# A change to a kernel

A Trainium2 kernel in raw Bass. Each change is traced through the code before it is run; then its result is given, and at the end why.

## The inputs

From the reference program:

~~~python
kernel_name = 'mk_decoder_postln_d1_seqx_r4_5c2a32'
~~~

The reference program's inputs, by name, type and shape:

~~~text
x: float32 [16, 112, 256]
ctx_2048: float32 [16, 375, 512]
mask_BxS2_if0: int32 [16, 375]
L0_attn_W_in: float32 [1024, 256]
L0_attn_conv_w: float32 [512, 4]
L0_attn_conv_b: float32 [512]
L0_attn_log_dt: float32 [512]
L0_attn_log_A_real: float32 [512, 8]
L0_attn_A_imag: float32 [512, 8]
L0_attn_C_re: float32 [512, 8]
L0_attn_C_im: float32 [512, 8]
L0_attn_D: float32 [512]
L0_attn_W_out: float32 [256, 512]
L0_xattn_W_in: float32 [256, 256]
L0_xattn_b_in: float32 [256]
L0_xattn_g_res: float32 [256]
L0_xattn_g_init: float32 [512]
L0_ffn_Wr: float32 [8, 256]
L0_ffn_br: float32 [8]
L0_ffn_W1: float32 [8, 1024, 256]
L0_ffn_b1: float32 [8, 1024]
L0_ffn_W2: float32 [8, 256, 1024]
L0_ffn_b2: float32 [8, 256]
~~~

## The kernel

This version passes the check below. Parts that the changes do not touch are left out, as marked.

~~~python
from contextlib import ExitStack
import math
import numpy as np
import concourse.bass as bass
from concourse import mybir
F32 = mybir.dt.float32
BF16 = mybir.dt.bfloat16
I32 = mybir.dt.int32
ALU = mybir.AluOpType
ACT = mybir.ActivationFunctionType
AX_X = mybir.AxisListType.X
NB, L, D = 16, 112, 256
H, MODES, TAPS = 512, 8, 4
C, PATCHES = 512, 375
NE, FF = 8, 1024
T = NB * L
P = 128
HT = H // P
DT = D // P
FT = FF // P
NC = 4
CB = NB // NC
CW = CB * L
NFFT = 2 * L
PT, PP = 3, 125
LO, LA = 16, L // 16
TILES = (T - NE) // P + NE
TPE = -(-T // P)
EPS = 1e-5
LOGP = -0.001
DECAY = -math.log(-math.expm1(LOGP))
BCOEF = math.exp(LOGP)
MAGIC = 1.5 * 2.0 ** 23
TWO_PI_HI = 6.28125
TWO_PI_LO = 2 * math.pi - TWO_PI_HI
PI_BELOW = 3.1415925
PAST = 1.0e4
def constant_columns():
    t = np.arange(L)
    parts = {}
    def put(name, a):
        full = np.zeros((P, a.shape[1]), np.float32)
        full[:a.shape[0]] = a
        parts[name] = full
    put("ident", np.eye(P))
    put("iota", np.tile(np.arange(P), (P, 1)))
    put("part", np.arange(P)[:, None])
    lags = list(LO * np.arange(LA)) + list(range(LO)) + [0.5]
    put("lags", np.tile(np.array(lags), (P, 1)))
    put("m_half", np.full((P, 1), -0.5))
    put("eps", np.full((P, 1), EPS))
    angle = 2 * np.pi * np.outer(t, t) / NFFT
    cos, sin = np.cos(angle), np.sin(angle)
    nyquist = (-1.0) ** t
# ... lines 55 to 70 left out
    put("seq_first_mT", np.tile(np.arange(NB) * L - T, (P, 1)))
    put("expert_m8", np.tile(np.arange(NE) - NE, (P, NB)))
    not_first = np.ones((NE, NB))
    not_first[:, 0] = 0
    put("seq_reset", np.tile(not_first.ravel(), (P, 1)))
    put("tile_from", np.tile(P * np.arange(TPE), (P, NE)))
    put("tile_no", np.tile(np.arange(TILES).repeat(NE), (P, 1)))
# ... lines 78 to 81 left out
    return at, np.concatenate(list(parts.values()), axis=1)
def need(engine, semaphore, value):
    if not (isinstance(value, int) and value <= 0):
        engine.wait_ge(semaphore, value)
def decoder_layer(nc, ins, out):
    at, _ = constant_columns()
    n_const = max(b for _, b in at.values())
    NLAG = LA + LO + 1
    with ExitStack() as ctx:
        def sb(name, shape, dt=F32):
            return ctx.enter_context(nc.sbuf_tensor(name, shape, dt))
        def sem(name):
            return ctx.enter_context(nc.semaphore(name))
        x2_rows = nc.dram_tensor("x2_rows", (T + 1, D), F32, kind="Internal").ap()
        ps = ctx.enter_context(nc.psum_tensor("ps", [P, 8, 512], F32))
        class Region:
            def __init__(self, tensor, words):
                self.tensor, self.words, self.used = tensor, words, 0
            def cut(self, words, rows=P):
                self.used += words
                assert self.used <= self.words, (self.used, self.words)
                return self.tensor[0:rows, self.used - words:self.used]
        consts = sb("consts", [P, n_const])
        n_early = at["eps"][1]
        def const(name, rows=P):
            a, b = at[name]
            return consts[0:rows, a:b]
# ... lines 109 to 112 left out
        w_x = sb("w_x", [P, DT, D])
        g_res = sb("g_res", [P, DT])
        w_r = sb("w_r", [P, DT, NE])
        b_r = sb("b_r", [L, NE])
        g_init = sb("g_init", [L, D])
# ... lines 118 to 168 left out
        plug = shared[0:L, 0:T]
        decay = shared[0:L + 1, 0:T]
        b2 = shared[:, :].rearrange("p (e d) -> p e d", e=NE)
        N_B = 10176
        stage_b = sb("stage_b", [P, N_B])
        r = Region(stage_b, N_B)
        def two(words, rows=P):
            return r.cut(2 * words, rows).rearrange("p (r n) -> p r n", r=2)
        prod = r.cut(4 * H, L).rearrange("p (s h) -> p s h", s=4)
        y_spec = r.cut(2 * H, L).rearrange("p (s h) -> p s h", s=2)
        z_act, gated = two(HT * L), two(HT * L)
        x_res, x1, x2_sum, x2, ctx_sb = two(D, L), two(D, L), two(D, L), two(D, L), two(C, L)
        late = r.used
        x1_pre = r.cut(D, L)
        x1_t, x2_t = two(DT * L), two(DT * L)
        u = two(D, L + 1)
        decay_b = two(L, L + 1)
        ctx_sq = r.cut(C // 2, L).bitcast(BF16)
        small_b = r.cut(80, L)
        bn = [small_b[:, 0:6], small_b[:, 6:12]]
        mv = [[small_b[:, 12 + 4 * n + 2 * q:14 + 4 * n + 2 * q] for q in range(2)] for n in range(2)]
        nr = [[small_b[:, 20 + 8 * n + 4 * q:24 + 8 * n + 4 * q] for q in range(2)] for n in range(2)]
        cs = [small_b[:, 36 + 4 * q:40 + 4 * q] for q in range(2)]
        rr = [small_b[:, 44 + 4 * q:48 + 4 * q] for q in range(2)]
        r = Region(stage_b, N_B)
        run = stage_b[0:L, late:late + T]
        r = Region(stage_b, N_B)
# ... lines 196 to 217 left out
        f_bn, f_mv, f_nr = r.cut(6), two(2), two(2)
# ... lines 219 to 225 left out
        b_step, ends_ps, ends_sb, hits_set, count_ps = (
            sem(s) for s in ("b_step", "ends_ps", "ends_sb", "hits_set", "count_ps"))
        run_set, plug_set, plug_scan, plug_ready, fall_step, decay_set, decay_kept = (
            sem(s) for s in ("run_set", "plug_set", "plug_scan", "plug_ready", "fall_step", "decay_set",
                             "decay_kept"))
# ... lines 231 to 236 left out
            sem(s) for s in ("dft_ps", "prod_set", "y_set", "z_ps", "z_set", "idft_ps", "gate_set", "out_ps"))
        x_loaded = [sem(f"x_loaded{q}") for q in range(2)]
        c_loaded = [sem(f"c_loaded{q}") for q in range(2)]
        pre_set, bn1_set, mv1_set, nr1_step, r1_set, x1_set = (
            sem(s) for s in ("pre_set", "bn1_set", "mv1_set", "nr1_step", "r1_set", "x1_set"))
        sq_set, cs_step, cs_set, u_set = (sem(s) for s in ("sq_set", "cs_step", "cs_set", "u_set"))
        x1t_ps, x1t_set, cross_ps, sum1_set, sum2_set = (
            sem(s) for s in ("x1t_ps", "x1t_set", "cross_ps", "sum1_set", "sum2_set"))
        bn2_set, mv2_set, nr2_step, r2_set, x2_set = (
            sem(s) for s in ("bn2_set", "mv2_set", "nr2_step", "r2_set", "x2_set"))
        x2_stored = [sem(f"x2_stored{q}") for q in range(2)]
        x2t_ps, x2t_set, logit_ps, logit_set = (
            sem(s) for s in ("x2t_ps", "x2t_set", "logit_ps", "logit_set"))
# ... lines 250 to 257 left out
        fb_set, fs_set, fbn_set, fmv_set, fn_step, fr_set, y_done = (
            sem(s) for s in ("fb_set", "fs_set", "fbn_set", "fmv_set", "fn_step", "fr_set", "y_done"))
        index_set, g_index_set = sem("index_set"), sem("g_index_set")
        PRO, EPI = 6, 4
        F_PRO, F_UNROLL = 4, 4
        F_AHEAD = 3
        def b_steps(engine, step):
            for s in range(PRO):
                step(s // 2, s % 2)
            with engine.Fori(PRO // 2, NB // 2) as pair:
                for q in range(2):
                    step(pair, q)
            for s in range(NB, NB + EPI):
                step(s // 2, s % 2)
        def seq(pair, q, lag):
            par, half = (q - lag) % 2, pair + (q - lag) // 2
            b = 2 * half + par
            if isinstance(b, int) and not 0 <= b < NB:
                return None, par, half
            return b, par, half
        def f_steps(engine, step, finish=None):
            groups = (TPE + 2 - F_PRO) // F_UNROLL
            for s in range(F_PRO):
# ... lines 281 to 286 left out
                def end(tiles):
                    for n in range(s, tiles + 2):
                        step(n // F_UNROLL, n % F_UNROLL, tiles)
                    if finish:
                        finish(tiles)
# ... lines 292 to 300 left out
        def tile_of(group, q, lag, tiles):
            place, g = (q - lag) % F_UNROLL, group + (q - lag) // F_UNROLL
            i = F_UNROLL * g + place
            if isinstance(i, int) and not 0 <= i < tiles:
                return None, place, g
            return i, place, g
        def apart(engine, *waits):
            waits = [(s, v if isinstance(v, int) else engine.snap(v)) for s, v in waits]
            if not all(isinstance(v, int) for _, v in waits):
                engine.wait_ge(loaded["consts"], 16)
            for s, v in waits:
                need(engine, s, v)
        K_PHASE = 7
        block = ctx.enter_context(nc.Block())
        @block.sync
        def _(sp):
# ... lines 317 to 319 left out
            def load_hid(c):
                sp.dma_start(hid_t[:, :, c * CW:(c + 1) * CW], ins["x_t"][:, :, c * CW:(c + 1) * CW])\
                  .then_inc(hid_loaded[c], 16)
# ... lines 323 to 340 left out
            def step(pair, q):
                b, par, half = seq(pair, q, 4)
                if b is not None:
                    sp.wait_ge(x2_set, b + 1)
                    sp.dma_start(x2_rows[bass.ds(b * L, L), :], x2[:, par, :]).then_inc(x2_stored[par], 16)
                b, par, half = seq(pair, q, 1)
                if b is not None:
                    sp.wait_ge(dft_ps, b + 1)
                    sp.dma_start(w2_flat[:, bass.ds(b * H, H)], w2_pieces[:, bass.ds(b * H, H)])\
                      .then_inc(loaded["w2"], 16)
                b, par, half = seq(pair, q, 0)
                if b is None:
                    return
                need(sp, u_set, b - 1)
                sp.dma_start(ctx_sb[:, par, :], ins["ctx"][b, :, :]).then_inc(c_loaded[par], 16)
                need(sp, pre_set, b - 1)
                sp.dma_start(x_res[:, par, :], ins["x"][b, :, :]).then_inc(x_loaded[par], 16)
                if isinstance(b, int) and b == 0:
                    sp.wait_ge(spec_set, HT)
                    sp.wait_ge(xt_ps, HT * NC)
                    sp.wait_ge(loaded["pad"], 16)
                if not isinstance(b, int):
                    sp.wait_ge(decay_set, 1)
                sp.dma_start(w1[:, half, par, :], ins["w1"][:, half, par, :]).then_inc(loaded["w1"], 16)
            b_steps(sp, step)
            sp.wait_ge(out_ps, NB)
            sp.wait_ge(gate_set, NB)
            sp.wait_ge(cross_ps, NB)
            sp.dma_start(shared[:, :], ins["b2"].to_broadcast([P, NE * D])).then_inc(loaded["b2"], 16)
            for e in range(NE // 2, NE):
                if e == NE - 1:
# ... lines 372 to 374 left out
        def _(pool):
            g = nc.gpsimd
            g.memset(ones16[:, :], 1.0).then_inc(ones_set, 1)
            g.memset(pad_row, 0.0).then_inc(pad_set, 1)
            pool.wait_ge(loaded["consts_early"], 16)
            g.tensor_copy(pick, ident[0:LA, 0:LA].unsqueeze(2).to_broadcast([LA, LA, L])).then_inc(pick_set, 1)
            done = 0
            def link(ins_):
                nonlocal done
                done += 1
                ins_.then_inc(k_pool, 1)
                pool.wait_ge(k_pool, done)
            def mul(o, a, b):
                link(g.tensor_tensor(o, a, b, ALU.mult))
            def add(o, a, b):
                link(g.tensor_tensor(o, a, b, ALU.add))
            def sub(o, a, b):
                link(g.tensor_tensor(o, a, b, ALU.subtract))
            def scale(o, a, m, c=0.0):
                link(g.tensor_scalar(o, a, m, c, ALU.mult, ALU.add))
            a_re, a_im, c_re, c_im = (ssm[:, n, :] for n in range(4))
            K = [km[:, n, :] for n in range(24)]
# ... lines 397 to 468 left out
                        modes_c[:, h], modes_a[:, h, a].unsqueeze(1).to_broadcast([P, LO, 2 * MODES]), ALU.mult)
                last.then_inc(k_prod_set, 1)
            m_half = const("m_half", L)
            def rsqrt(o, a, tmp_, chain, count):
                g.tensor_tensor(tmp_, a, const("eps", a.shape[0]), ALU.add).then_inc(chain, 1)
                pool.wait_ge(chain, count + 1)
                return g.tensor_tensor(o, tmp_, m_half[0:o.shape[0]], ALU.pow)
            pool.wait_ge(loaded["consts"], 16)
            g.tensor_copy(tri16[:, :], const("earlier", L)).then_inc(tri_set, 1)
            g.tensor_copy(iota16[:, :], const("iota", L)).then_inc(tri_set, 1)
            def step(pair, q):
                b, par, half = seq(pair, q, 1)
                if b is not None:
                    pool.wait_ge(sq_set, b + 1)
                    need(pool, u_set, b - 1)
                    g.tensor_tensor(cs[par][:, 1:2], cs[par][:, 0:1], const("eps", L), ALU.add).then_inc(cs_step, 1)
                    pool.wait_ge(cs_step, b + 1)
                    g.tensor_tensor(rr[par][:, 0:1], cs[par][:, 1:2], m_half, ALU.pow).then_inc(cs_set, 1)
                b, par, half = seq(pair, q, 0)
                if b is not None:
                    pool.wait_ge(prod_set, b + 1)
                    need(pool, idft_ps, b)
                    g.tensor_tensor(y_spec[:, 0, :], prod[:, 0, :], prod[:, 1, :], ALU.subtract)
                    g.tensor_tensor(y_spec[:, 1, :], prod[:, 2, :], prod[:, 3, :], ALU.add).then_inc(y_set, 1)
                b, par, half = seq(pair, q, 2)
                if b is not None:
                    pool.wait_ge(mv1_set, b + 1)
                    need(pool, x1_set, b - 1)
                    need(pool, sum1_set, b - 1)
                    n_ = nr[0][par]
                    rsqrt(n_[:, 1:2], mv[0][par][:, 1:2], n_[:, 0:1], nr1_step, 5 * b).then_inc(nr1_step, 1)
                    pool.wait_ge(nr1_step, 5 * b + 2)
                    g.tensor_tensor(n_[:, 2:3], mv[0][par][:, 1:2], n_[:, 1:2], ALU.mult).then_inc(nr1_step, 1)
                    pool.wait_ge(nr1_step, 5 * b + 3)
                    g.tensor_tensor(n_[:, 2:3], n_[:, 2:3], n_[:, 1:2], ALU.mult).then_inc(nr1_step, 1)
                    pool.wait_ge(nr1_step, 5 * b + 4)
                    rsqrt(n_[:, 3:4], n_[:, 2:3], n_[:, 0:1], nr1_step, 5 * b + 4).then_inc(r1_set, 1)
                b, par, half = seq(pair, q, 3)
                if b is not None:
                    pool.wait_ge(mv2_set, b + 1)
                    need(pool, x2_set, b - 1)
                    rsqrt(nr[1][par][:, 1:2], mv[1][par][:, 1:2], nr[1][par][:, 0:1], nr2_step, b)\
                        .then_inc(r2_set, 1)
            b_steps(pool, step)
            pool.wait_ge(in_tile_set, 1)
            g.tensor_tensor(token_parts[:, :, 0, :], in_tile,
# ... lines 515 to 518 left out
            def take_index(i, place):
                g.tensor_copy(g_index[:, place, :], token_of[:, bass.ds(i, 1)]).then_inc(g_index_set, 1)
            def gather(place, index):
                g.indirect_dma_start(rows[:, place, :], None, x2_rows, bass.IndirectOffsetOnAxis(
                    ap=index, axis=0)).then_inc(rows_loaded[place], 16)
# ... lines 524 to 527 left out
            def f_step(group, q, tiles=TILES):
# ... lines 529 to 537 left out
                if ahead is not None:
                    pool.wait_ge(g_index_set, ahead - F_AHEAD + 1)
                if i is not None:
                    g.tensor_tensor(f_nr[:, par, 0:1], f_mv[:, par, 1:2], const("eps"), ALU.add).then_inc(fn_step, 1)
                if ahead is not None:
                    gather(a_place, g_index[:, a_place, :])
                if i is not None:
                    pool.wait_ge(fn_step, i + 1)
                    g.tensor_tensor(f_nr[:, par, 1:2], f_nr[:, par, 0:1], m_half_f, ALU.pow).then_inc(fr_set, 1)
                    apart(pool, (y_done, i + 1))
                    g.tensor_copy(f_index[:, par, :], token_of[:, bass.ds(i, 1)]).then_inc(index_set, 1)
                    apart(pool, (index_set, i + 1))
                    g.indirect_dma_start(out, bass.IndirectOffsetOnAxis(
                        ap=f_index[:, par, :], axis=0), y_row[:, par, :], None,
                        bounds_check=last_token, oob_is_err=False).then_inc(rows_out[place], 16)
            def finish(tiles):
                for i in range(tiles + 1, min(tiles + F_AHEAD, TILES)):
                    pool.wait_ge(rows_loaded[i % 4], 16 * (i // 4 + 1))
                for place in range(4):
                    pool.wait_ge(rows_out[place], 16 * len(range(place, tiles, 4)))
            f_steps(pool, f_step, finish)
        @block.scalar
        def _(act):
# ... lines 561 to 570 left out
            def a_step(c, h):
                unit = HT * c + h
                par = h % 2
                act.wait_ge(in_ps, unit + 1)
                need(act, act_x, unit - 1)
                a.activation(conv_acc[:, par, :], ps[:, h, 0:CW], ACT.Copy, scale=conv_w[:, h, TAPS - 1:TAPS])\
                 .then_inc(acc_set, 1)
            def a_silu(unit, h):
                par = h % 2
                act.wait_ge(conv_done, unit + 1)
                need(act, xt_ps, unit - 1)
                a.activation(conv_x[:, par, :], conv_acc[:, par, :], ACT.Silu, bias=conv_b[:, h:h + 1])\
                 .then_inc(act_x, 1)
            def a_move(c, h):
                unit = HT * c + h
                act.wait_ge(xt_ps, unit + 1)
                a.activation(x_time[:, bass.ds(CB * c, CB), h * P:(h + 1) * P],
                             ps[0:L, 4 + h % 2, :].rearrange("p (b h) -> p b h", b=CB), ACT.Copy)\
                 .then_inc(xt_set, 1)
            def a_unit(c, h):
                before = (c, h - 1) if h else (c - 1, HT - 1)
                if not (isinstance(c, int) and before[0] < 0):
                    a_silu(HT * c + h - 1, (h - 1) % HT)
                if not (isinstance(c, int) and (c, h) == (NC - 1, HT - 1)):
                    a_step(*((c, h + 1) if h < HT - 1 else (c + 1, 0)))
                before2 = (c, h - 2) if h >= 2 else (c - 1, h + HT - 2)
                if not (isinstance(c, int) and before2[0] < 0):
                    a_move(*before2)
# ... lines 599 to 620 left out
            for h in range(HT):
                tile = slice(h * P, (h + 1) * P)
                act.wait_ge(kern_ps, h + 1)
                a.activation(kern_t[:, tile], ps[0:L, 4, tile], ACT.Copy).then_inc(kern_sb, 1)
                act.wait_ge(spec_ps, h + 1)
                a.activation(spec[:, :, tile], ps[0:L, 5:8, tile], ACT.Copy).then_inc(spec_set, 1)
            def step(pair, q):
                b, par, half = seq(pair, q, 1)
                if b is not None:
                    act.wait_ge(c_loaded[par], 16 * (half + 1))
                    need(act, cs_set, b - 1)
                    need(act, sq_set, b)
                    a.activation(ctx_sq, ctx_sb[:, par, :], ACT.Square, scale=C ** -0.5, accum_out=cs[par][:, 0:1])\
                     .then_inc(sq_set, 1)
                b, par, half = seq(pair, q, 2)
                if b is not None:
                    act.wait_ge(decay_set, 1)
                    need(act, cross_ps, b - 1)
                    a.activation(decay_b[:, par, :], decay[:, bass.ds(b * L, L)], ACT.Copy).then_inc(decay_kept, 1)
                b, par, half = seq(pair, q, 0)
                if b is not None:
                    act.wait_ge(z_ps, b + 1)
                    need(act, gate_set, b - 1)
                    a.activation(z_act[:, par, :], ps[:, 2, 0:HT * L], ACT.Silu).then_inc(z_set, 1)
                b, par, half = seq(pair, q, 3)
                if b is not None:
                    act.wait_ge(x1t_ps, b + 1)
                    need(act, cross_ps, b - 1)
                    a.activation(x1_t[:, par, :], ps[:, 5, 0:DT * L], ACT.Copy).then_inc(x1t_set, 1)
                b, par, half = seq(pair, q, 4)
                if b is not None:
                    act.wait_ge(x2t_ps, b + 1)
                    need(act, logit_ps, b - 1)
                    a.activation(x2_t[:, par, :], ps[:, 7, 0:DT * L], ACT.Copy).then_inc(x2t_set, 1)
                if isinstance(pair, int) and (pair, q) == (0, 0):
                    act.wait_ge(plug_ready, 2)
                    a.activation(fall, fall, ACT.Exp, scale=-DECAY).then_inc(fall_step, 1)
# ... lines 658 to 673 left out
            def move_rows(i, place):
                par = place % 2
                act.wait_ge(rt_ps, i + 1)
                need(act, ht_ps, i - 1)
                a.activation(rows_t[:, par, :], ps[:, 6, 0:D], ACT.Copy).then_inc(rt_set, 1)
# ... lines 679 to 684 left out
        def _(dve):
# ... lines 686 to 703 left out
            def phase(ins_):
                nonlocal done
                done += 1
                ins_.then_inc(k_phase, 1)
                dve.wait_ge(k_phase, done)
# ... lines 709 to 771 left out
            dve.wait_ge(plug_ready, 1)
            v.tensor_scalar(fall, plug, const("part", L), 0.0, ALU.subtract, ALU.max).then_inc(plug_ready, 1)
            dve.wait_ge(loaded["consts"], 16)
            def normalize(o, src, m, rs):
                return v.tensor_scalar(o, src, m, rs, ALU.subtract, ALU.mult)
            def step(pair, q):
                b, par, half = seq(pair, q, 3)
                if b is not None:
                    dve.wait_ge(r1_set, b + 1)
                    need(dve, x1t_ps, b - 1)
                    need(dve, sum1_set, b - 1)
                    normalize(x1[:, par, :], x1_pre, mv[0][par][:, 0:1], nr[0][par][:, 1:2]).then_inc(x1_set, 1)
                b, par, half = seq(pair, q, 0)
                if b is not None:
                    dve.wait_ge(dft_ps, b + 1)
                    dve.wait_ge(spec_set, HT)
                    need(dve, y_set, b)
                    for n, (x_part, k_part) in enumerate(((0, 0), (1, 1), (0, 1), (1, 2))):
                        last = v.tensor_tensor(prod[:, n, :], ps[0:L, x_part, :], spec[:, k_part, :], ALU.mult)
                    last.then_inc(prod_set, 1)
                b, par, half = seq(pair, q, 4)
                if b is not None:
                    dve.wait_ge(r2_set, b + 1)
                    need(dve, x2t_ps, b - 1)
                    need(dve, x2_stored[par], 16 * half)
                    normalize(x2[:, par, :], x2_sum[:, par, :], mv[1][par][:, 0:1], nr[1][par][:, 1:2])\
                        .then_inc(x2_set, 1)
                b, par, half = seq(pair, q, 2)
                if b is not None:
                    dve.wait_ge(cs_set, b + 1)
                    dve.wait_ge(b_step, 6 + DT + 1)
                    need(dve, cross_ps, b - 1)
                    v.scalar_tensor_tensor(u[0:L, par, :], ctx_sb[:, par, 0:D], rr[par][:, 0:1], g_init[:, :],
                                           ALU.mult, ALU.mult).then_inc(u_set, 1)
                b, par, half = seq(pair, q, 1)
                if b is not None:
                    dve.wait_ge(idft_ps, b + 1)
# ... lines 809 to 813 left out
                if b is not None:
                    dve.wait_ge(out_ps, b + 1)
                    dve.wait_ge(x_loaded[par], 16 * (half + 1))
                    need(dve, x1_set, b)
                    v.tensor_tensor(x1_pre, ps[0:L, 4, 0:D], x_res[:, par, :], ALU.add).then_inc(pre_set, 1)
                    dve.wait_ge(pre_set, b + 1)
                    v.bn_stats(bn[0], x1_pre).then_inc(bn1_set, 1)
                    apart(dve, (bn1_set, b + 1), (r1_set, b - 1))
                    v.bn_aggr(mv[0][par], bn[0]).then_inc(mv1_set, 1)
                b, par, half = seq(pair, q, 3)
                if b is not None:
                    dve.wait_ge(cross_ps, b + 1)
                    dve.wait_ge(x1_set, b + 1)
                    need(dve, x2_set, b - 1)
                    s2 = x2_sum[:, par, :]
                    v.scalar_tensor_tensor(s2, ps[0:L, 6, 0:D], nr[0][par][:, 3:4], x1[:, par, :],
                                           ALU.mult, ALU.add).then_inc(sum1_set, 1)
                    dve.wait_ge(sum1_set, b + 1)
                    v.tensor_tensor(s2, s2, ps[0:L, 6, D:2 * D], ALU.add).then_inc(sum2_set, 1)
                    dve.wait_ge(sum2_set, b + 1)
                    v.bn_stats(bn[1], s2).then_inc(bn2_set, 1)
                    apart(dve, (bn2_set, b + 1), (r2_set, b - 1))
                    v.bn_aggr(mv[1][par], bn[1]).then_inc(mv2_set, 1)
                b, par, half = seq(pair, q, 4)
                if b is not None:
# ... lines 839 to 841 left out
                if isinstance(pair, int) and (pair, q) == (0, 0):
                    dve.wait_ge(loaded["small"], 16 * 9)
                    for k in range(DT):
                        v.tensor_scalar(w_x[:, k, :], w_x[:, k, :], g_res[:, k:k + 1], None, ALU.mult).then_inc(b_step, 1)
                    v.tensor_scalar(g_init[:, :], g_init[:, :], BCOEF, None, ALU.mult).then_inc(b_step, 1)
                if isinstance(pair, int) and (pair, q) == (0, 1):
                    dve.wait_ge(fall_step, 1)
# ... lines 849 to 852 left out
            def link(ins_):
                nonlocal done
                done += 1
                ins_.then_inc(r_step, 1)
                dve.wait_ge(r_step, done)
# ... lines 858 to 916 left out
            def take_w1(i, place):
                e = dve.value_load(tile_expert[0:1, bass.ds(i, 1)], min_val=0, max_val=NE - 1)
                need(dve, ht_ps, i - 1)
                v.tensor_copy(w1_now[place % 2], w1[:, e, :, :]).then_inc(w1_now_set, 1)
# ... lines 921 to 950 left out
        def _(pe):
# ... lines 952 to 958 left out
            def a_in(c, h):
                unit = HT * c + h
                need(pe, conv_done, unit - HT + 1)
                for k in range(DT):
                    last_ = m.matmul(ps[:, h, 0:CW], w_in[:, k, h * P:(h + 1) * P],
                                     hid_t[:, k, bass.ds(c * CW, CW)], start=(k == 0), stop=(k == DT - 1))
                last_.then_inc(in_ps, 1)
            def a_turn(unit, h):
                pe.wait_ge(act_x, unit + 1)
                need(pe, xt_set, unit - 1)
                for b in range(CB):
                    last_ = m.transpose(ps[0:L, 4 + h % 2, b * P:(b + 1) * P],
                                        conv_x[:, h % 2, b * L:(b + 1) * L], ident)
                last_.then_inc(xt_ps, 1)
            def a_unit(c, h):
                a_in(c, h)
                a_turn(HT * c + h - 2, (h - 2) % HT)
# ... lines 976 to 1002 left out
            def transform(pair, q):
                b, par, half = seq(pair, q, 0)
                if b is not None:
                    need(pe, prod_set, b)
                    m.matmul(ps[0:L, 0, :], const("f_re", L), x_time[:, b, :], start=True, stop=True)
                    m.matmul(ps[0:L, 1, :], const("f_im", L), x_time[:, b, :], start=True, stop=True)\
                     .then_inc(dft_ps, 1)
            def gate_input(pair, q):
                b, par, half = seq(pair, q, 0)
                if b is not None:
                    need(pe, z_set, b)
                    for h in range(HT):
                        for k in range(DT):
                            last_ = m.matmul(ps[:, 2, h * L:(h + 1) * L], w_in[:, k, H + h * P:H + (h + 1) * P],
                                             hid_t[:, k, bass.ds(b * L, L)], start=(k == 0), stop=(k == DT - 1))
                    last_.then_inc(z_ps, 1)
            def turn_kernel(h):
                pe.wait_ge(k_sum, 2 * (h + 1))
                m.transpose(ps[0:L, 4, h * P:(h + 1) * P], kern[:, h, :], ident).then_inc(kern_ps, 1)
            def kernel_spectrum(h):
                tile = slice(h * P, (h + 1) * P)
                pe.wait_ge(kern_sb, h + 1)
                need(pe, spec_set, h)
                for s, name in enumerate(("f_re", "f_im0", "f_d")):
                    last = m.matmul(ps[0:L, 5 + s, tile], const(name, L), kern_t[:, tile], start=True, stop=True)
                last.then_inc(spec_ps, 1)
# ... lines 1029 to 1042 left out
            def step(pair, q):
                if not (isinstance(pair, int) and (pair, q) == (0, 0)):
                    for part in ((gate_input, transform) if isinstance(pair, int) and (pair, q) == (0, 1)
                                 else (transform, gate_input)):
                        part(pair, q)
                b, par, half = seq(pair, q, 1)
                if b is not None:
                    pe.wait_ge(y_set, b + 1)
                    need(pe, gate_set, b)
                    for h in range(HT):
                        for s, name in enumerate(("g_re", "g_im")):
                            last_ = m.matmul(ps[:, 3, h * L:(h + 1) * L], y_spec[:, s, h * P:(h + 1) * P],
                                             const(name, L), start=(s == 0), stop=(s == 1))
                    last_.then_inc(idft_ps, 1)
                b, par, half = seq(pair, q, 3)
                if b is not None:
                    pe.wait_ge(x1_set, b + 1)
                    need(pe, x1t_set, b)
                    for k in range(DT):
                        last_ = m.transpose(ps[:, 5, k * L:(k + 1) * L], x1[:, par, k * P:(k + 1) * P],
                                            ident[0:L, 0:L])
                    last_.then_inc(x1t_ps, 1)
                b, par, half = seq(pair, q, 2)
                if b is not None:
                    pe.wait_ge(gate_set, b + 1)
                    need(pe, pre_set, b)
                    for h in range(HT):
                        last_ = m.matmul(ps[0:L, 4, 0:D], gated[:, par, h * L:(h + 1) * L], w_out[:, h, :],
                                         start=(h == 0), stop=(h == HT - 1))
                    last_.then_inc(out_ps, 1)
                b, par, half = seq(pair, q, 4)
                if b is not None:
                    pe.wait_ge(x2_set, b + 1)
                    need(pe, x2t_set, b)
                    need(pe, logit_set, b)
                    for k in range(DT):
                        last_ = m.transpose(ps[:, 7, k * L:(k + 1) * L], x2[:, par, k * P:(k + 1) * P],
                                            ident[0:L, 0:L])
                    last_.then_inc(x2t_ps, 1)
                b, par, half = seq(pair, q, 3)
                if b is not None:
                    pe.wait_ge(x1t_set, b + 1)
                    pe.wait_ge(b_step, 6 + DT + 1)
                    need(pe, sum2_set, b)
                    for k in range(DT):
                        m.matmul(ps[0:L, 6, 0:D], x1_t[:, par, k * L:(k + 1) * L], w_x[:, k, :],
                                 start=(k == 0), stop=(k == DT - 1))
                    pe.wait_ge(u_set, b + 1)
                    pe.wait_ge(decay_kept, b + 1)
                    m.matmul(ps[0:L, 6, D:2 * D], decay_b[:, par, :], u[:, par, :], start=True, stop=True)\
                     .then_inc(cross_ps, 1)
                b, par, half = seq(pair, q, 4)
                if b is not None:
                    pe.wait_ge(x2t_set, b + 1)
                    for k in range(DT):
                        last_ = m.matmul(ps[0:L, 7, 256:256 + NE], x2_t[:, par, k * L:(k + 1) * L], w_r[:, k, :],
                                         start=(k == 0), stop=(k == DT - 1))
                    last_.then_inc(logit_ps, 1)
            b_steps(pe, step)
            pe.wait_ge(ones_set, 1)
# ... lines 1103 to 1113 left out
            def turn_rows(i, place, gr):
                pe.wait_ge(rows_loaded[place], 16 * (gr + 1))
                need(pe, rt_set, i)
                for k in range(DT):
                    last_ = m.transpose(ps[:, 6, k * P:(k + 1) * P], rows[:, place, k * P:(k + 1) * P], ident)
                last_.then_inc(rt_ps, 1)
# ... lines 1120 to 1150 left out
def kernel(**inputs):
# ... lines 1152 to 1156 left out
    def rows(x, tiles):
        return x.reshape(tiles, P, *x.shape[1:]).swapaxes(0, 1)
# ... lines 1159 to 1187 left out
    for name, x in laid.items():
        x = _np.ascontiguousarray(x)
        arrays[f"in_{name}"] = x
        ins[name] = nc.dram_tensor(f"in_{name}", x.shape, _mybir.dt.from_np(x.dtype), kind="ExternalInput").ap()
    out = nc.dram_tensor("out_0", (T, D), F32, kind="ExternalOutput").ap()
# ... lines 1193 to 1196 left out
~~~

## The check

Each version is built for the chip and then run in the instruction-level simulator with its race detector on. The run must end, and the outputs must be finite and agree with the reference within bounds. A version can fail by a data race, a semaphore race, a deadlock, NaN or inf, wrong values, a read of memory that it has not written, or a refusal by the build. The simulator fills memory that was never written with NaN and refuses most reads of bytes that still belong to an earlier tile. The race detector takes semaphore waits and drains, with what follows from them, as order. Queue order serves between TensorE's matmuls and transposes, except in the row-tile case below; on another engine it does not order a compute instruction's write after an earlier compute instruction's read, whatever the distance. It also counts as data races, when nothing orders them, two engines on one PSUM bank and 32-partition quadrant, reads included; two matmuls from different row tiles of one tiling mode into one bank and quadrant; and two Pool instructions in which different Q7 cores both read or both write the same 16 partitions, the cores being counted from each operand's start partition. A wait on an engine's compute instruction covers its earlier compute instructions. Most reads of SBUF or PSUM bytes last written under another tensor's name are refused, padding included.

## Change 1, to the kernel above

~~~diff
--- before.py
+++ after.py
@@ -27,6 +27,7 @@
 TILES = (T - NE) // P + NE
 TPE = -(-T // P)
 EPS = 1e-5
+EPS_R = EPS * EPS / (1 + EPS)
 LOGP = -0.001
 DECAY = -math.log(-math.expm1(LOGP))
 BCOEF = math.exp(LOGP)
@@ -48,7 +49,7 @@
     lags = list(LO * np.arange(LA)) + list(range(LO)) + [0.5]
     put("lags", np.tile(np.array(lags), (P, 1)))
     put("m_half", np.full((P, 1), -0.5))
-    put("eps", np.full((P, 1), EPS))
+    put("eps", np.tile(np.array([EPS, EPS_R]), (P, 1)))
     angle = 2 * np.pi * np.outer(t, t) / NFFT
     cos, sin = np.cos(angle), np.sin(angle)
     nyquist = (-1.0) ** t
@@ -169,7 +170,7 @@
         plug = shared[0:L, 0:T]
         decay = shared[0:L + 1, 0:T]
         b2 = shared[:, :].rearrange("p (e d) -> p e d", e=NE)
-        N_B = 10176
+        N_B = 10960
         stage_b = sb("stage_b", [P, N_B])
         r = Region(stage_b, N_B)
         def two(words, rows=P):
@@ -179,17 +180,19 @@
         z_act, gated = two(HT * L), two(HT * L)
         x_res, x1, x2_sum, x2, ctx_sb = two(D, L), two(D, L), two(D, L), two(D, L), two(C, L)
         late = r.used
-        x1_pre = r.cut(D, L)
+        x1_pre, x1_r = two(D, L), two(D, L)
         x1_t, x2_t = two(DT * L), two(DT * L)
         u = two(D, L + 1)
         decay_b = two(L, L + 1)
         ctx_sq = r.cut(C // 2, L).bitcast(BF16)
-        small_b = r.cut(80, L)
-        bn = [small_b[:, 0:6], small_b[:, 6:12]]
-        mv = [[small_b[:, 12 + 4 * n + 2 * q:14 + 4 * n + 2 * q] for q in range(2)] for n in range(2)]
-        nr = [[small_b[:, 20 + 8 * n + 4 * q:24 + 8 * n + 4 * q] for q in range(2)] for n in range(2)]
-        cs = [small_b[:, 36 + 4 * q:40 + 4 * q] for q in range(2)]
-        rr = [small_b[:, 44 + 4 * q:48 + 4 * q] for q in range(2)]
+        small_b = r.cut(80, L + 1)
+        bn = [small_b[0:L, 0:6], small_b[0:L, 6:12]]
+        mv = [[small_b[0:L, 12 + 4 * n + 2 * q:14 + 4 * n + 2 * q] for q in range(2)] for n in range(2)]
+        nr = [[small_b[0:L, 20 + 8 * n + 4 * q:24 + 8 * n + 4 * q] for q in range(2)] for n in range(2)]
+        cs = small_b[0:L, 36:38]
+        cs_eps = small_b[0:L, 38:40]
+        rr = small_b[:, 44:46]
+        ve = [small_b[0:L, 46 + 4 * q:49 + 4 * q] for q in range(2)]
         r = Region(stage_b, N_B)
         run = stage_b[0:L, late:late + T]
         r = Region(stage_b, N_B)
@@ -237,11 +240,12 @@
             sem(s) for s in ("dft_ps", "prod_set", "y_set", "z_ps", "z_set", "idft_ps", "gate_set", "out_ps"))
         x_loaded = [sem(f"x_loaded{q}") for q in range(2)]
         c_loaded = [sem(f"c_loaded{q}") for q in range(2)]
-        pre_set, bn1_set, mv1_set, nr1_step, r1_set, x1_set = (
-            sem(s) for s in ("pre_set", "bn1_set", "mv1_set", "nr1_step", "r1_set", "x1_set"))
-        sq_set, cs_step, cs_set, u_set = (sem(s) for s in ("sq_set", "cs_step", "cs_set", "u_set"))
-        x1t_ps, x1t_set, cross_ps, sum1_set, sum2_set = (
-            sem(s) for s in ("x1t_ps", "x1t_set", "cross_ps", "sum1_set", "sum2_set"))
+        pre_set, bn1_set, mv1_set, nr1_step, r1_set, x1r_set, x1_set = (
+            sem(s) for s in ("pre_set", "bn1_set", "mv1_set", "nr1_step", "r1_set", "x1r_set", "x1_set"))
+        sq_set, cs_step, cs_set, u_set, one_set = (
+            sem(s) for s in ("sq_set", "cs_step", "cs_set", "u_set", "one_set"))
+        x1t_ps, x1t_set, cross_ps, sum2_set = (
+            sem(s) for s in ("x1t_ps", "x1t_set", "cross_ps", "sum2_set"))
         bn2_set, mv2_set, nr2_step, r2_set, x2_set = (
             sem(s) for s in ("bn2_set", "mv2_set", "nr2_step", "r2_set", "x2_set"))
         x2_stored = [sem(f"x2_stored{q}") for q in range(2)]
@@ -262,12 +266,7 @@
         F_PRO, F_UNROLL = 4, 4
         F_AHEAD = 3
         def b_steps(engine, step):
-            for s in range(PRO):
-                step(s // 2, s % 2)
-            with engine.Fori(PRO // 2, NB // 2) as pair:
-                for q in range(2):
-                    step(pair, q)
-            for s in range(NB, NB + EPI):
+            for s in range(NB + EPI):
                 step(s // 2, s % 2)
         def seq(pair, q, lag):
             par, half = (q - lag) % 2, pair + (q - lag) // 2
@@ -359,7 +358,7 @@
                     sp.wait_ge(spec_set, HT)
                     sp.wait_ge(xt_ps, HT * NC)
                     sp.wait_ge(loaded["pad"], 16)
-                if not isinstance(b, int):
+                if b >= PRO:
                     sp.wait_ge(decay_set, 1)
                 sp.dma_start(w1[:, half, par, :], ins["w1"][:, half, par, :]).then_inc(loaded["w1"], 16)
             b_steps(sp, step)
@@ -376,6 +375,7 @@
             g = nc.gpsimd
             g.memset(ones16[:, :], 1.0).then_inc(ones_set, 1)
             g.memset(pad_row, 0.0).then_inc(pad_set, 1)
+            g.memset(small_b, 1.0).then_inc(one_set, 1)
             pool.wait_ge(loaded["consts_early"], 16)
             g.tensor_copy(pick, ident[0:LA, 0:LA].unsqueeze(2).to_broadcast([LA, LA, L])).then_inc(pick_set, 1)
             done = 0
@@ -469,21 +469,18 @@
                         modes_c[:, h], modes_a[:, h, a].unsqueeze(1).to_broadcast([P, LO, 2 * MODES]), ALU.mult)
                 last.then_inc(k_prod_set, 1)
             m_half = const("m_half", L)
-            def rsqrt(o, a, tmp_, chain, count):
-                g.tensor_tensor(tmp_, a, const("eps", a.shape[0]), ALU.add).then_inc(chain, 1)
-                pool.wait_ge(chain, count + 1)
-                return g.tensor_tensor(o, tmp_, m_half[0:o.shape[0]], ALU.pow)
             pool.wait_ge(loaded["consts"], 16)
             g.tensor_copy(tri16[:, :], const("earlier", L)).then_inc(tri_set, 1)
             g.tensor_copy(iota16[:, :], const("iota", L)).then_inc(tri_set, 1)
+            pool.wait_ge(one_set, 1)
             def step(pair, q):
                 b, par, half = seq(pair, q, 1)
-                if b is not None:
+                if b is not None and par == 1:
                     pool.wait_ge(sq_set, b + 1)
-                    need(pool, u_set, b - 1)
-                    g.tensor_tensor(cs[par][:, 1:2], cs[par][:, 0:1], const("eps", L), ALU.add).then_inc(cs_step, 1)
-                    pool.wait_ge(cs_step, b + 1)
-                    g.tensor_tensor(rr[par][:, 0:1], cs[par][:, 1:2], m_half, ALU.pow).then_inc(cs_set, 1)
+                    need(pool, decay_kept, b - 1)
+                    g.tensor_tensor(cs_eps, cs, const("eps", L)[:, 0:1].to_broadcast([L, 2]), ALU.add).then_inc(cs_step, 1)
+                    pool.wait_ge(cs_step, half + 1)
+                    g.tensor_tensor(rr[0:L, :], cs_eps, m_half.to_broadcast([L, 2]), ALU.pow).then_inc(cs_set, 1)
                 b, par, half = seq(pair, q, 0)
                 if b is not None:
                     pool.wait_ge(prod_set, b + 1)
@@ -492,23 +489,24 @@
                     g.tensor_tensor(y_spec[:, 1, :], prod[:, 2, :], prod[:, 3, :], ALU.add).then_inc(y_set, 1)
                 b, par, half = seq(pair, q, 2)
                 if b is not None:
+                    mean, var, n_ = mv[0][par][:, 0:1], mv[0][par][:, 1:2], nr[0][par]
                     pool.wait_ge(mv1_set, b + 1)
                     need(pool, x1_set, b - 1)
-                    need(pool, sum1_set, b - 1)
-                    n_ = nr[0][par]
-                    rsqrt(n_[:, 1:2], mv[0][par][:, 1:2], n_[:, 0:1], nr1_step, 5 * b).then_inc(nr1_step, 1)
-                    pool.wait_ge(nr1_step, 5 * b + 2)
-                    g.tensor_tensor(n_[:, 2:3], mv[0][par][:, 1:2], n_[:, 1:2], ALU.mult).then_inc(nr1_step, 1)
-                    pool.wait_ge(nr1_step, 5 * b + 3)
-                    g.tensor_tensor(n_[:, 2:3], n_[:, 2:3], n_[:, 1:2], ALU.mult).then_inc(nr1_step, 1)
-                    pool.wait_ge(nr1_step, 5 * b + 4)
-                    rsqrt(n_[:, 3:4], n_[:, 2:3], n_[:, 0:1], nr1_step, 5 * b + 4).then_inc(r1_set, 1)
+                    g.tensor_tensor(ve[par][:, 0:2], var.to_broadcast([L, 2]), const("eps", L), ALU.add).then_inc(nr1_step, 1)
+                    pool.wait_ge(nr1_step, 2 * b + 1)
+                    g.tensor_tensor(n_[:, 0:2], ve[par][:, 0:2], m_half.to_broadcast([L, 2]), ALU.pow).then_inc(nr1_step, 1)
+                    apart(pool, (nr1_step, 2 * b + 2))
+                    g.tensor_scalar(n_[:, 2:4], n_[:, 0:2], mean, -1.0, ALU.mult, ALU.mult).then_inc(r1_set, 1)
                 b, par, half = seq(pair, q, 3)
                 if b is not None:
+                    mean, var, n_ = mv[1][par][:, 0:1], mv[1][par][:, 1:2], nr[1][par]
                     pool.wait_ge(mv2_set, b + 1)
                     need(pool, x2_set, b - 1)
-                    rsqrt(nr[1][par][:, 1:2], mv[1][par][:, 1:2], nr[1][par][:, 0:1], nr2_step, b)\
-                        .then_inc(r2_set, 1)
+                    g.tensor_tensor(ve[par][:, 2:3], var, const("eps", L)[:, 0:1], ALU.add).then_inc(nr2_step, 1)
+                    pool.wait_ge(nr2_step, 2 * b + 1)
+                    g.tensor_tensor(n_[:, 0:1], ve[par][:, 2:3], m_half, ALU.pow).then_inc(nr2_step, 1)
+                    apart(pool, (nr2_step, 2 * b + 2))
+                    g.tensor_scalar(n_[:, 1:2], n_[:, 0:1], mean, -1.0, ALU.mult, ALU.mult).then_inc(r2_set, 1)
             b_steps(pool, step)
             pool.wait_ge(in_tile_set, 1)
             g.tensor_tensor(token_parts[:, :, 0, :], in_tile,
@@ -538,7 +536,7 @@
                 if ahead is not None:
                     pool.wait_ge(g_index_set, ahead - F_AHEAD + 1)
                 if i is not None:
-                    g.tensor_tensor(f_nr[:, par, 0:1], f_mv[:, par, 1:2], const("eps"), ALU.add).then_inc(fn_step, 1)
+                    g.tensor_tensor(f_nr[:, par, 0:1], f_mv[:, par, 1:2], const("eps")[:, 0:1], ALU.add).then_inc(fn_step, 1)
                 if ahead is not None:
                     gather(a_place, g_index[:, a_place, :])
                 if i is not None:
@@ -625,18 +623,38 @@
                 act.wait_ge(spec_ps, h + 1)
                 a.activation(spec[:, :, tile], ps[0:L, 5:8, tile], ACT.Copy).then_inc(spec_set, 1)
             def step(pair, q):
+                b, par, half = seq(pair, q, 3)
+                if b is not None:
+                    act.wait_ge(r1_set, b + 1)
+                    need(act, x1t_ps, b - 1)
+                    need(act, sum2_set, b - 1)
+                    a.activation(x1_r[:, par, :], x1_pre[:, par, :], ACT.Identity, scale=nr[0][par][:, 1:2],
+                                 bias=nr[0][par][:, 3:4]).then_inc(x1r_set, 1)
+                    a.activation(x1[:, par, :], x1_pre[:, par, :], ACT.Identity, scale=nr[0][par][:, 0:1],
+                                 bias=nr[0][par][:, 2:3]).then_inc(x1_set, 1)
+                b, par, half = seq(pair, q, 4)
+                if b is not None:
+                    act.wait_ge(r2_set, b + 1)
+                    need(act, x2t_ps, b - 1)
+                    need(act, x2_stored[par], 16 * half)
+                    a.activation(x2[:, par, :], x2_sum[:, par, :], ACT.Identity, scale=nr[1][par][:, 0:1],
+                                 bias=nr[1][par][:, 1:2]).then_inc(x2_set, 1)
                 b, par, half = seq(pair, q, 1)
                 if b is not None:
+                    if isinstance(b, int) and b == 0:
+                        act.wait_ge(one_set, 1)
                     act.wait_ge(c_loaded[par], 16 * (half + 1))
-                    need(act, cs_set, b - 1)
+                    need(act, cs_set, half)
                     need(act, sq_set, b)
-                    a.activation(ctx_sq, ctx_sb[:, par, :], ACT.Square, scale=C ** -0.5, accum_out=cs[par][:, 0:1])\
+                    a.activation(ctx_sq, ctx_sb[:, par, :], ACT.Square, scale=C ** -0.5, accum_out=cs[:, par:par + 1])\
                      .then_inc(sq_set, 1)
                 b, par, half = seq(pair, q, 2)
                 if b is not None:
                     act.wait_ge(decay_set, 1)
+                    act.wait_ge(cs_set, half + 1)
                     need(act, cross_ps, b - 1)
-                    a.activation(decay_b[:, par, :], decay[:, bass.ds(b * L, L)], ACT.Copy).then_inc(decay_kept, 1)
+                    a.activation(decay_b[:, par, :], decay[:, bass.ds(b * L, L)], ACT.Copy, scale=rr[:, par:par + 1])\
+                     .then_inc(decay_kept, 1)
                 b, par, half = seq(pair, q, 0)
                 if b is not None:
                     act.wait_ge(z_ps, b + 1)
@@ -775,12 +793,6 @@
             def normalize(o, src, m, rs):
                 return v.tensor_scalar(o, src, m, rs, ALU.subtract, ALU.mult)
             def step(pair, q):
-                b, par, half = seq(pair, q, 3)
-                if b is not None:
-                    dve.wait_ge(r1_set, b + 1)
-                    need(dve, x1t_ps, b - 1)
-                    need(dve, sum1_set, b - 1)
-                    normalize(x1[:, par, :], x1_pre, mv[0][par][:, 0:1], nr[0][par][:, 1:2]).then_inc(x1_set, 1)
                 b, par, half = seq(pair, q, 0)
                 if b is not None:
                     dve.wait_ge(dft_ps, b + 1)
@@ -789,20 +801,12 @@
                     for n, (x_part, k_part) in enumerate(((0, 0), (1, 1), (0, 1), (1, 2))):
                         last = v.tensor_tensor(prod[:, n, :], ps[0:L, x_part, :], spec[:, k_part, :], ALU.mult)
                     last.then_inc(prod_set, 1)
-                b, par, half = seq(pair, q, 4)
-                if b is not None:
-                    dve.wait_ge(r2_set, b + 1)
-                    need(dve, x2t_ps, b - 1)
-                    need(dve, x2_stored[par], 16 * half)
-                    normalize(x2[:, par, :], x2_sum[:, par, :], mv[1][par][:, 0:1], nr[1][par][:, 1:2])\
-                        .then_inc(x2_set, 1)
                 b, par, half = seq(pair, q, 2)
                 if b is not None:
-                    dve.wait_ge(cs_set, b + 1)
+                    dve.wait_ge(c_loaded[par], 16 * (half + 1))
                     dve.wait_ge(b_step, 6 + DT + 1)
                     need(dve, cross_ps, b - 1)
-                    v.scalar_tensor_tensor(u[0:L, par, :], ctx_sb[:, par, 0:D], rr[par][:, 0:1], g_init[:, :],
-                                           ALU.mult, ALU.mult).then_inc(u_set, 1)
+                    v.tensor_tensor(u[0:L, par, :], ctx_sb[:, par, 0:D], g_init[:, :], ALU.mult).then_inc(u_set, 1)
                 b, par, half = seq(pair, q, 1)
                 if b is not None:
                     dve.wait_ge(idft_ps, b + 1)
@@ -814,10 +818,10 @@
                 if b is not None:
                     dve.wait_ge(out_ps, b + 1)
                     dve.wait_ge(x_loaded[par], 16 * (half + 1))
-                    need(dve, x1_set, b)
-                    v.tensor_tensor(x1_pre, ps[0:L, 4, 0:D], x_res[:, par, :], ALU.add).then_inc(pre_set, 1)
+                    need(dve, x1_set, b - 1)
+                    v.tensor_tensor(x1_pre[:, par, :], ps[0:L, 4, 0:D], x_res[:, par, :], ALU.add).then_inc(pre_set, 1)
                     dve.wait_ge(pre_set, b + 1)
-                    v.bn_stats(bn[0], x1_pre).then_inc(bn1_set, 1)
+                    v.bn_stats(bn[0], x1_pre[:, par, :]).then_inc(bn1_set, 1)
                     apart(dve, (bn1_set, b + 1), (r1_set, b - 1))
                     v.bn_aggr(mv[0][par], bn[0]).then_inc(mv1_set, 1)
                 b, par, half = seq(pair, q, 3)
@@ -826,10 +830,7 @@
                     dve.wait_ge(x1_set, b + 1)
                     need(dve, x2_set, b - 1)
                     s2 = x2_sum[:, par, :]
-                    v.scalar_tensor_tensor(s2, ps[0:L, 6, 0:D], nr[0][par][:, 3:4], x1[:, par, :],
-                                           ALU.mult, ALU.add).then_inc(sum1_set, 1)
-                    dve.wait_ge(sum1_set, b + 1)
-                    v.tensor_tensor(s2, s2, ps[0:L, 6, D:2 * D], ALU.add).then_inc(sum2_set, 1)
+                    v.tensor_tensor(s2, ps[0:L, 6, 0:D], x1[:, par, :], ALU.add).then_inc(sum2_set, 1)
                     dve.wait_ge(sum2_set, b + 1)
                     v.bn_stats(bn[1], s2).then_inc(bn2_set, 1)
                     apart(dve, (bn2_set, b + 1), (r2_set, b - 1))
@@ -842,7 +843,8 @@
                 if isinstance(pair, int) and (pair, q) == (0, 0):
                     dve.wait_ge(loaded["small"], 16 * 9)
                     for k in range(DT):
-                        v.tensor_scalar(w_x[:, k, :], w_x[:, k, :], g_res[:, k:k + 1], None, ALU.mult).then_inc(b_step, 1)
+                        v.tensor_scalar(w_x[:, k, :], w_x[:, k, :], g_res[:, k:k + 1], (1 + EPS) ** -0.5, ALU.mult, ALU.mult)\
+                         .then_inc(b_step, 1)
                     v.tensor_scalar(g_init[:, :], g_init[:, :], BCOEF, None, ALU.mult).then_inc(b_step, 1)
                 if isinstance(pair, int) and (pair, q) == (0, 1):
                     dve.wait_ge(fall_step, 1)
@@ -1056,10 +1058,10 @@
                     last_.then_inc(idft_ps, 1)
                 b, par, half = seq(pair, q, 3)
                 if b is not None:
-                    pe.wait_ge(x1_set, b + 1)
+                    pe.wait_ge(x1r_set, b + 1)
                     need(pe, x1t_set, b)
                     for k in range(DT):
-                        last_ = m.transpose(ps[:, 5, k * L:(k + 1) * L], x1[:, par, k * P:(k + 1) * P],
+                        last_ = m.transpose(ps[:, 5, k * L:(k + 1) * L], x1_r[:, par, k * P:(k + 1) * P],
                                             ident[0:L, 0:L])
                     last_.then_inc(x1t_ps, 1)
                 b, par, half = seq(pair, q, 2)
@@ -1086,10 +1088,10 @@
                     need(pe, sum2_set, b)
                     for k in range(DT):
                         m.matmul(ps[0:L, 6, 0:D], x1_t[:, par, k * L:(k + 1) * L], w_x[:, k, :],
-                                 start=(k == 0), stop=(k == DT - 1))
+                                 start=(k == 0), stop=False)
                     pe.wait_ge(u_set, b + 1)
                     pe.wait_ge(decay_kept, b + 1)
-                    m.matmul(ps[0:L, 6, D:2 * D], decay_b[:, par, :], u[:, par, :], start=True, stop=True)\
+                    m.matmul(ps[0:L, 6, 0:D], decay_b[:, par, :], u[:, par, :], start=False, stop=True)\
                      .then_inc(cross_ps, 1)
                 b, par, half = seq(pair, q, 4)
                 if b is not None:
~~~

### Trace

1. Hunks in order.
- `EPS_R`; const "eps" grows to two columns.
- `N_B` 10176 to 10960; `x1_pre` doubled, `x1_r` added; `small_b` gets 113 rows; `cs`, `cs_eps`, `rr`, `ve` re-cut.
- Semaphores: `x1r_set`, `one_set` added, `sum1_set` gone.
- `b_steps` unrolled to 20 plain steps; SP test becomes `b >= PRO`.
- Pool: memset of `small_b`; context rsqrt per pair of sequences; layer-norm chains rewritten as scale and bias.
- ACT: takes both normalizations; Square writes `cs[:, par]`; `decay_b` scaled by `rr`.
- DVE: loses normalizations; `u` no longer uses `rr` or waits `cs_set`; one add makes `x2_sum`; `w_x` scaled.
- PE: transposes `x1_r`; cross and decay products accumulate in bank 6 columns 0:256.

2. Space inside `stage_b`. `prod` 2048, `y_spec` 1024, `z_act`/`gated` 1792, four pairs of D 2048, `ctx_sb` 1024: `late` = 7936. Then 512 + 512 + 896 + 512 + 224 + 256 + 80 gives 10928 of 10960 words. `run` covers 7936 to 9728, below `small_b` at 10848. The growth of about 3 KiB per partition is small and the kernel's total cannot be formed from the printed lines.

3. Arithmetic. Formerly the cross product was scaled by `(var/(var+eps)+eps)^-0.5`, on x1 scaled by `(var+eps)^-0.5`. The product is `[(1+eps)(var + eps^2/(1+eps))]^-0.5`, which is `EPS_R` with `(1 + EPS) ** -0.5` put into `w_x`. Bias columns 2:4 are `-mean` times columns 0:2, and ACT computes `func(scale*in+bias)`. `rr` is a row factor of `u`, so it may sit on the rows of `decay_b`; row 112 must stay 1, and the memset gives it 1.0 while Pool writes only `rr[0:L, :]`. The values agree.

4. Does bank 6 accumulate properly? `start=(k == 0)` clears the bank's bits for the quadrants written, k = 1 adds, then `start=False` adds over the same columns and rows. The Trainium skill's PSUM page states add where the bit is set. One group at a time, with `need(pe, sum2_set, b)` before it. Nothing is lost.

5. Memset against later writers of `small_b`. ACT waits `one_set` before its first accumulator write; Pool waits it before `step`. DVE's first `bn_stats` follows `out_ps`, which follows gate, idft and `y_set` from Pool after the memset. Ordered.

6. `cs`, `cs_eps`, `rr` reuse. Square b=2 waits `cs_set` 1, so the first pair's pow is done. Pool for b=3 waits `sq_set` 4, which follows that, closing `cs_eps` reuse on Pool itself; `need(pool, decay_kept, b - 1)` = 2 covers both reads of `rr`.

7. Could the pairing deadlock? At step 2 ACT issues Square b=1, then decay b=0 waiting `cs_set` 1. Pool step 2 begins with `sq_set` 2, supplied just before on ACT. Step 3 on ACT opens with `r1_set` 1, needing Pool step 2 and DVE's `mv1_set` 1; these need `out_ps` 1 and `gate_set` 1, and PE's step 2 needs `z_set` 2 from ACT step 1. No cycle. The last pair, b=15 at step 16, has both Squares.

8. Double buffers. `x1_pre` b=2 is written after `x1_set` 1; the `x1_r` read of b=0 is issued before that x1 on ACT. x1 waits `sum2_set` b-1, `x1_r` waits `x1t_ps` b-1, `nr` waits `x1_set` b-1, `mv` waits `r1_set` b-1. Each covers sequence b-2.

9. Who now protects `ctx_sb`? It has two readers: ACT Square (lag 1) and DVE `u` (lag 2). SP reloads slot b%2 after `need(sp, u_set, b - 1)`. Formerly `u` waited `cs_set` b+1, itself behind `sq_set` b+1, so `u_set` stood for both readers. Now DVE has `dve.wait_ge(c_loaded[par], 16 * (half + 1))`, `b_step` and `need(dve, cross_ps, b - 1)`: no direct Square edge remains. Question: does another chain order Square b before the load of b+2?

10. First trip, load of b=2 into slot 0: SP at step 2 waits `dft_ps` 2, then `u_set` 1. `u` for b=0 is DVE step 2, after `prod` for b=2. Printed waits on DVE before it in these steps: `dft_ps` 3, `spec_set` HT, `y_set` 2, `idft_ps` 1, `loaded["small"]` 144, `fall_step` 1, `c_loaded[0]` 16 and `b_step` 9. `y_set` 2 is Pool step 1; there the lag-1 part has b=0, `par == 1` false, so no `sq_set` wait was made. `dft_ps` 3 is PE step 2's transform, behind `prod_set` 2; PE step 1 before it waits `z_set` 1 and `y_set` 1. `z_set` 1 and `fall_step` 1 come from ACT step 0. Square b=0 is in ACT step 1, before z b=1. None of these reaches it.

11. Hidden lines: those of DVE's gate (lag 1, b=0) and of the decay build at (0, 1) are left out. The gate needs `z_act` for b=0, which is `z_set` 1 at ACT step 0; the decay build takes `fall_step`, raised at ACT (0, 0). Nothing printed suggests a Square edge there.

12. Middle trips. b=1: DVE step 3 waits `y_set` 3, Pool step 2, after `sq_set` 2: covered. b=2: DVE step 3's tail waits `cross_ps` 1, after `x1t_set` 1, issued on ACT step 3 after Square b=2: covered before `u` in step 4. Later even sequences follow the same chain. So the exposed pair is the load of b=2 against Square b=0.

13. SP's DMA writes `ctx_sb[:, 0, :]` while nothing orders ACT's read of the same words before it. The `c_loaded[0]` wait for 16 cannot be met by the second load's increments alone, since `u` b=0 already saw 16; the memory access is what lacks order.

14. Forecast: the numbers and the accumulation hold and no deadlock is seen. The removed `cs_set` wait on `u` leaves the first reload of `ctx_sb` slot 0 unordered with the Square of sequence 0, so the race detector should report a data race. The remaining doubt is an unseen wait in the gate or decay lines.

Verdict before the run: it fails with a data race (chance of passing: 14 in 100).

### Result

The version failed with a data race.

~~~text
RaceCondition: Single-core race (core 0)
WRITE(stage_b) without proper synchronization with prior op READ(stage_b) which is Activation instruction #73, but this WRITE is only synchronized with Activation instructions through #72. The current op is SDMA packets on HWDGE queue of SP (qSPDynamicHW) engines 0,1,2,3,4,5,6,7,8,9,10,11,12,13,14,15 (#31 on engine 0).
Prior Instruction I-1287 : ACT Activation wait:S[c_loaded0]>=16 out=[dt.bfloat16@stage_b_set+21184:[[21920, 112], [1, 512]], dt.float32@stage_b_set+10884:[[10960, 112], [1, 1]]] in=[dt.float32@stage_b_set+6912:[[10960, 112], [1, 512]], 0, 0.04419417382415922, 0] func=ActivationFunctionType.Square  update:S[sq_set]++1
Current Instruction I-90 :  SP DMACopy wait:S[u_set]>=1 out=[dt.float32@stage_b_set+6912:[[10960, 112], [1, 512]]] in=[dt.float32@in_ctx_set+114688:[[512, 112], [1, 512]]] queue=qSPDynamicHW mode=Copy oob_is_err=True cce_op=AluOpType.bypass single_packet=False ant_dge_precooked=True  update:S[c_loaded0]+=16
~~~

## Trying a fix

Steps 9 to 13 found this. SP's I-90, waiting `u_set` 1, writes `ctx_sb` slot 0 at word 6912; ACT's Square I-1287, #73, reads it, and order reaches only #72. The load must itself wait for Square b-2, `sq_set` b-1, leaving `u` free of `cs_set`.

~~~diff
--- before.py
+++ after.py
@@ -352,4 +352,5 @@
                     return
                 need(sp, u_set, b - 1)
+                need(sp, sq_set, b - 1)
                 sp.dma_start(ctx_sb[:, par, :], ins["ctx"][b, :, :]).then_inc(c_loaded[par], 16)
                 need(sp, pre_set, b - 1)
~~~

Square b-2 raises `sq_set` to b-1, so both readers of the slot now finish before its reload, and ACT's `c_loaded` wait precedes the next increments. Square b-2 stands in ACT step b-1 and needs only earlier loads, so no cycle appears. No space changes. The other double buffers keep their waits, and DVE's `pre_set` wait covers reuse of `bn[0]`. The remaining risk is a second fault hidden by the first, perhaps in left-out lines or numerical bounds. Chance of passing: 84 in 100.

The patched version passed the check.

The run confirms that the added `sq_set` wait orders the reload after Square; the patched version was not run on a chip. The patch cures the fault and keeps the change, giving up a reload that starts before Square ends. The try's "must itself wait" is too strict: a wait for `sq_set` b+1 before DVE's `u` of sequence b would also serve, through `u_set` (not run). The forecast's "needs only earlier loads" is false: Square also has `need(act, cs_set, half)`, and ACT step b-1 has other waits before it.

## Why change 1 failed

Before the change, `u` waited `dve.wait_ge(cs_set, b + 1)`, and Pool raised `cs_set` after `sq_set`, so `u_set` stood for both readers. The check takes semaphore waits and drains, with what follows from them, as order, and a reload needs such order after each compute instruction that reads the tile. The Trainium skill's architecture page calls unsynchronized concurrent access to the same memory a real hazard: on a chip Square could read the new block and give a wrong scale (not run).

The trace in hindsight. Steps 9 and 10 decided it: the dropped `cs_set` wait, then the walk through DVE step 2's waits, none reaching Square b = 0. Step 12's narrowing to that pair recounts correctly. Step 11 rested on left-out gate and decay lines; the result settles that doubt, since no unseen wait gives the order. The pass of the patched version fits steps 3 to 8.

To carry over. When a reader of a double-buffered tile stops using another engine's result, and so drops that wait, check whether its semaphore also told the reloading DMA that the other reader had finished, taking the first trip on its own.
